# A change to a kernel

A Trainium2 kernel in raw Bass. Each change is traced through the code before it is run; then its result is given, and at the end why.

## The inputs

The reference program's inputs, by name, type and shape:

~~~text
x: float32 [12500, 16]
src: int32 [412500]
dst: int32 [412500]
edge_attr_8: float32 [412500, 8]
edge_weight: float32 [412500]
L0_gnn_W1: float32 [32, 16]
L0_gnn_b1: float32 [32]
L0_gnn_W2: float32 [16, 32]
L0_gnn_b2: float32 [16]
L1_gnn_node_enc_w0: float32 [16, 64]
L1_gnn_node_enc_b0: float32 [64]
L1_gnn_node_enc_w1: float32 [64, 64]
L1_gnn_node_enc_b1: float32 [64]
L1_gnn_node_enc_g: float32 [64]
L1_gnn_node_enc_beta: float32 [64]
L1_gnn_edge_enc_w0: float32 [8, 64]
L1_gnn_edge_enc_b0: float32 [64]
L1_gnn_edge_enc_w1: float32 [64, 64]
L1_gnn_edge_enc_b1: float32 [64]
L1_gnn_edge_enc_g: float32 [64]
L1_gnn_edge_enc_beta: float32 [64]
L1_gnn_edge_blk_w0: float32 [2, 192, 64]
L1_gnn_edge_blk_b0: float32 [2, 64]
L1_gnn_edge_blk_w1: float32 [2, 64, 64]
L1_gnn_edge_blk_b1: float32 [2, 64]
L1_gnn_edge_blk_g: float32 [2, 64]
L1_gnn_edge_blk_beta: float32 [2, 64]
L1_gnn_node_blk_w0: float32 [2, 128, 64]
L1_gnn_node_blk_b0: float32 [2, 64]
L1_gnn_node_blk_w1: float32 [2, 64, 64]
L1_gnn_node_blk_b1: float32 [2, 64]
L1_gnn_node_blk_g: float32 [2, 64]
L1_gnn_node_blk_beta: float32 [2, 64]
L1_gnn_dec_w0: float32 [64, 64]
L1_gnn_dec_b0: float32 [64]
L1_gnn_dec_w1: float32 [64, 16]
L1_gnn_dec_b1: float32 [16]
~~~

## The kernel

This version passes the check below. Parts that the changes do not touch are left out, as marked.

~~~python
import itertools
import concourse.bass as bass
from concourse import mybir
from contextlib import ExitStack
F32, I32, BF16, F16 = mybir.dt.float32, mybir.dt.int32, mybir.dt.bfloat16, mybir.dt.float16
ACT = mybir.ActivationFunctionType
ALU = mybir.AluOpType
AX = mybir.AxisListType
N = 12500
E = 412500
C = 98
NP = 128 * C
G = 8
# ... lines 14 to 22 left out
XP = 3
GL, GN = 14, 7
# ... lines 25 to 32 left out
class Mark:
    def __init__(self, sem):
        self.sem, self.base = sem, 0
    def __call__(self, n):
        return self.sem, self.base + n
# ... lines 38 to 41 left out
def build(nc, a, out):
    ctx = ExitStack()
    with ctx:
# ... lines 45 to 69 left out
        ps = [pair[i // 2][:, 512 * (i % 2):512 * (i % 2) + 512] for i in range(6)]
        psw = ctx.enter_context(nc.psum_tensor("psw", [128, 1024], F32))
        ident = sbuf(ctx, "ident", [128, 128])
        iow = sbuf(ctx, "iow", [128, 128])
        iop = sbuf(ctx, "iop", [128, 1])
# ... lines 75 to 85 left out
        e_w1 = [sbuf(ctx, f"e_w1_{i}", [128, 128]) for i in range(3)]
# ... lines 87 to 91 left out
        e_b0 = sbuf(ctx, "e_b0", [128, 1])
        zw = [sbuf(ctx, f"zw{i}", [128, 128]) for i in range(2)]
        gct = [sbuf(ctx, f"gct{i}", [128, 1]) for i in range(2)]
# ... lines 95 to 125 left out
        def newton(eng, y, v, t, m):
# ... lines 127 to 129 left out
            for _ in range(3):
# ... lines 131 to 135 left out
                last = eng.scalar_tensor_tensor(out=y, in0=m, scalar=1.5, in1=y, op0=ALU.add, op1=ALU.mult)
# ... lines 137 to 144 left out
        def tables():
            with ExitStack() as c:
# ... lines 147 to 227 left out
                def pool(eng):
# ... lines 229 to 232 left out
                    eng.iota(iowi[:, :], pattern=[[1, 128]], base=0, channel_multiplier=0).then_inc(g_made.sem, 1)
                    eng.iota(iopi[:, :], pattern=[[0, 1]], base=0, channel_multiplier=1).then_inc(g_made.sem, 1)
                    eng.iota(iogi[:, :], pattern=[[1, GN]], base=0, channel_multiplier=GN).then_inc(g_made.sem, 1)
                    eng.iota(ioti[:, :], pattern=[[128, NB]], base=0, channel_multiplier=1).then_inc(g_made.sem, 1)
                    eng.iota(ionn[:, :], pattern=[[1, 128]], base=0, channel_multiplier=128).then_inc(g_made.sem, 1)
# ... lines 238 to 255 left out
                def dve(eng):
# ... lines 257 to 282 left out
                    eng.tensor_tensor_scan(cum[:, :], one2[:, :], hist[:, :], 0.0, ALU.mult, ALU.add).then_inc(v_made.sem, 1)
# ... lines 284 to 303 left out
                    eng.tensor_tensor(gi[:, :], nn[:, :], cum[:, :], ALU.add).then_inc(v_made.sem, 1)
# ... lines 305 to 327 left out
                    eng.tensor_tensor_scan(runs[:, :], chain[:, :], into, 0.0, ALU.mult, ALU.add).then_inc(v_made.sem, 1)
# ... lines 329 to 341 left out
        def weights():
            with ExitStack() as c:
# ... lines 344 to 370 left out
                d_w, d_wa, d_x, d_dl, d_out = [mark(f"d_{n}") for n in ("w", "wa", "x", "dl", "out2")]
# ... lines 372 to 422 left out
                def act(eng):
                    warm(eng)
                    for i in range(2):
                        eng.dma_start(gct[i][0:64, :], colv(gsrc[i])).then_inc(d_wa.sem, 16)
                        eng.dma_start(gct[i][64:128, :], colv(gsrc[i])).then_inc(d_wa.sem, 16)
# ... lines 428 to 436 left out
                    eng.dma_start(e_b0[0:64, :], colv(a["L1_gnn_edge_enc_b0"])).then_inc(d_wa.sem, 16)
                    eng.dma_start(e_b0[64:128, :], colv(a["L1_gnn_edge_enc_b0"])).then_inc(d_wa.sem, 16)
# ... lines 439 to 478 left out
                def degrees(eng, first, end):
                    for n in range(first, end):
# ... lines 481 to 486 left out
                        eng.tensor_tensor(h, dst, bc(node, [128, DC, 128]), ALU.is_equal)
# ... lines 488 to 492 left out
                        eng.tensor_tensor(cv, cv, ad[:, :, 1:2], ALU.add)
# ... lines 494 to 496 left out
                        eng.tensor_tensor(dv, dv, ad[:, :, 0:1], ALU.add)
# ... lines 498 to 512 left out
                def row_of(eng, to, node):
                    eng.tensor_scalar(to[:, :], node, 1.0 / GL, -(GL - 1) / (2.0 * GL), ALU.mult, ALU.add)
                    eng.drain()
                    eng.tensor_scalar(to[:, :], to[:, :], ROUND, None, ALU.add)
                    eng.drain()
                    eng.tensor_scalar(to[:, :], to[:, :], -ROUND, None, ALU.add)
                    eng.drain()
                def dve(eng):
# ... lines 521 to 535 left out
                    eng.scalar_tensor_tensor(out=colT[:, :], in0=rown[:, :], scalar=-float(GL), in1=colT[:, :].bitcast(I32),
                                             op0=ALU.mult, op1=ALU.add)
# ... lines 538 to 540 left out
                    for i in range(6):
# ... lines 542 to 549 left out
                        diagonal(eng, e_w1[i] if i < 3 else n_w1[i - 3], w1t[i])
# ... lines 551 to 561 left out
                    eng.tensor_scalar(dg[:, :], dsum[:, :], 1.0, None, ALU.add)
# ... lines 563 to 576 left out
        def drive(eng, step, tail):
            for j in range(19):
                step(j, j // 8, j % 8)
            with eng.Fori(2, (NIST - 3) // 8) as i:
                for b in range(3, 11):
                    step(i * 8 + b, i, b)
            for j in range(NIST, NIST + tail):
                step(j, j // 8, j % 8)
        def turns(k, d):
            return (NIST - k + d - 1) // d
        def stage(j, off):
            return not isinstance(j, int) or 0 <= j - off < NIST
        def done(eng, sem, j, off):
            v = j - (off - 1)
            if not isinstance(v, int) or v > 0:
                eng.wait_ge(sem.sem, v + sem.base)
        def landed(eng, sems, n, i, b, off):
            d = len(sems)
            gen = i * (8 // d) + (b - off) // d
            if not isinstance(gen, int) or gen >= 0:
                m = sems[(b - off) % d]
                eng.wait_ge(m.sem, (gen + 1) * (16 * n) + m.base)
        def halves(eng, m, j, off, n):
            v = (j - off) * 2 + n
            if not isinstance(v, int) or v > 0:
                eng.wait_ge(m.sem, v + m.base)
# ... lines 603 to 605 left out
        def onehot(eng, P, columns, j):
            return eng.tensor_tensor(P[:, :, :], bc(columns.rearrange("p (o e) -> p o e", o=1), [128, G, 128]),
                                     bc(dlT[:, bass.ds(j * G, G)].rearrange("p (s o) -> p s o", o=1), [128, G, 128]),
                                     ALU.is_equal)
        L_BW, L_Z, L_PT, L_PRE = 2, 2, 3, 4
        v_p, p_seg, a_seg, a_h, p_pre, p_x, a_sq, v_ln, v_msg = [
            mark(f"e_{n}") for n in ("vp", "pseg", "aseg", "ah", "ppre", "px", "asq", "vln", "vmsg")]
        v_pt, p_rt, v_sum = [mark(f"e_{n}") for n in ("vpt", "prt", "vsum")]
        p_u, v_red, v_tab = [mark(f"e_{n}") for n in ("pu", "vred", "vtab")]
        p_pe, a_he, p_xe, a_sqe, v_lne, p_zt, a_zt = [
# ... lines 616 to 618 left out
        s_g, s_z, s_at, s_so, s_ro, s_dl, s_bw = [[mark(f"e_{n}{b}") for b in range(m)]
                                                  for n, m in (("g", 8), ("z", 4), ("at", 2), ("so", 2), ("ro", 2), ("dl", 2), ("bw", 4))]
# ... lines 621 to 628 left out
        def conv_loop(tag, table, blank=False):
            FG, GA = 16, G - XP
            L_GA, L_LN, L_SEG, L_ST = 3, 5, 6, 7
            held = ys[:, :, :]
            seg_rows = seg16_d.rearrange("w t f -> w (t f)")
            with ExitStack() as c:
                def many(name, shape, dt=F32, n=2):
                    return [sbuf(c, f"{tag}_{name}{b}", shape, dt) for b in range(n)]
                columns = ps[4][:, 0:128]
                ix = many("ix", [128, G], I32, n=8)
                gt = many("gt", [128, G, FG], n=8)
                P = many("P", [128, G, 128], BF16)
                R = many("R", [128, G, FG])
                sg = many("sg", [128, G * FG])
                Oh, dl = many("Oh", [128, GN, XP * 128], BF16), many("dl", [128, 2 * XP * 128], F16)
# ... lines 644 to 650 left out
                def sp(eng):
# ... lines 652 to 656 left out
                    def step(j, i, b):
                        if stage(j, 0) and b % 2 == 0:
                            h = (b // 2) % 2
                            done(eng, v_pt, j, 3)
                            settle(eng, s_m[0])
                            eng.dma_start(dl[h][:, :].rearrange("p (o e) -> p o e", o=2),
                                          hp_d[bass.ds(j, 2), :].partition_broadcast(128)).then_inc(s_dl[h].sem, 16)
                    drive(eng, step, 0)
                    if blank:
                        eng.wait_ge(*s_blank(32))
                def pool(eng):
                    def step(j, i, b):
                        if stage(j, L_GA):
                            k = (b - L_GA) % 8
                            done(eng, v_ix, j, L_GA)
                            done(eng, v_msg, j, L_GA + 8)
                            settle(eng, s_m[1])
                            for s in range(GA):
                                eng.indirect_dma_start(out=gt[k][:, s, :], out_offset=None, in_=table[:, :],
                                                       in_offset=bass.IndirectOffsetOnAxis(ap=ix[k][:, s:s + 1], axis=0),
                                                       ).then_inc(s_g[k].sem, 16)
                    drive(eng, step, L_GA)
                    gather_lasts(eng, seg16_d, FG)
                def dve(eng):
                    eng.tensor_copy(columns, iow[:, :])
# ... lines 682 to 685 left out
                    def chosen(j, k, k8):
                        done(eng, p_u, j, L_LN)
                        for t in range(XP):
                            last = eng.scalar_tensor_tensor(
                                out=own[:, t, :, :], in0=bc(iow[:, 0:GL].rearrange("p (f l) -> p f l", f=1), [128, FG, GL]),
                                scalar=colT[:, bass.ds((j - L_LN) * XP + t, 1)],
                                in1=near_out(k, t).rearrange("p (f l) -> p f l", l=GL), op0=ALU.is_equal, op1=ALU.mult)
# ... lines 693 to 704 left out
                    def step(j, i, b):
                        if stage(j, 0):
                            landed(eng, s_g, GA, i, b, 5)
                            eng.tensor_copy(ix[(b + 3) % 8][:, :], srcT[:, bass.ds((j + 3) * G, G)]).then_inc(v_ix.sem, 1)
                        if stage(j, L_PT):
                            t = b - L_PT
                            h = (t // 2) % 2
                            eng.wait_ge(s_dl[h].sem, (i * 2 + t // 4 + 1) * 16 + s_dl[h].base)
                            done(eng, p_u, j, L_PT + 2)
                            for g in range(GN):
                                last = eng.tensor_scalar(Oh[t % 2][:, g, :], dl[h][:, t % 2 * XP * 128:(t % 2 + 1) * XP * 128],
                                                         iog[:, g:g + 1], None, ALU.is_equal)
                            last.then_inc(v_pt.sem, 1)
                        if stage(j, L_LN):
                            k, k8 = (b - L_LN) % 2, (b - L_LN) % 8
                            chosen(j, k, k8)
                            done(eng, p_seg, j, L_LN + 2)
                            landed(eng, s_g, GA, i, b, L_LN)
                            eng.tensor_tensor(R[k][:, :, :], gt[k8][:, :, :],
                                              bc(ew[:, bass.ds((j - L_LN) * G, G)].rearrange("p (s o) -> p s o", o=1), [128, G, FG]),
                                              ALU.mult)
                            eng.drain()
                            message_parts(eng, k).then_inc(v_msg.sem, 1)
                            onehot(eng, P[k], columns, j - L_LN).then_inc(v_p.sem, 1)
                    drive(eng, step, L_LN)
# ... lines 730 to 741 left out
                def act(eng):
                    warm(eng)
                    def step(j, i, b):
                        if stage(j, L_SEG):
                            k = (b - L_SEG) % 2
                            done(eng, p_seg, j, L_SEG)
                            landed(eng, s_so, 1, i, b, L_SEG + 2)
                            eng.activation(sg[k][:, :], psw[:, 0:G * FG], ACT.Copy).then_inc(a_seg.sem, 1)
                        if stage(j, L_ST):
                            k = (b - L_ST) % 2
                            done(eng, a_seg, j, L_ST)
                            settle(eng, s_m[0])
                            eng.dma_start(seg_rows[:, bass.ds((j - L_ST) * (G * FG), G * FG)], sg[k][:, :]).then_inc(s_so[k].sem, 16)
                    drive(eng, step, L_ST)
                    for k in range(2):
                        eng.wait_ge(*s_so[k](16 * turns(k, 2)))
                def pe(eng):
                    eng.wait_ge(*v_tab(1))
                    def step(j, i, b):
                        if stage(j, L_PRE):
                            k = (b - L_PRE) % 2
                            done(eng, v_pt, j, L_PRE)
                            done(eng, v_red, j, L_PRE + 2)
                            for t in range(XP):
                                for g in range(GN):
                                    for n in range(3):
                                        last = eng.matmul(near_out(k, t), Oh[k][:, g, 128 * t:128 * t + 128],
                                                          part[n][:, g, :, :].rearrange("p f l -> p (f l)"),
                                                          start=g == 0 and n == 0 and t % 2 == 0, stop=g == GN - 1 and n == 2,
                                                          skip_group_check=True)
                            last.then_inc(p_u.sem, 1)
                        if stage(j, L_SEG):
                            k = (b - L_SEG) % 2
                            done(eng, v_p, j, L_SEG)
                            done(eng, v_msg, j, L_SEG)
                            done(eng, a_seg, j, L_SEG + 1)
                            for s in range(G):
                                t = SLOT_TILE[s]
                                for n in range(3):
                                    last = eng.matmul(psw[:, FG * t:FG * t + FG], P[k][:, s, :], Rp[k][:, s, n, :], start=n == 0, stop=n == 2)
                            last.then_inc(p_seg.sem, 1)
                    drive(eng, step, L_SEG)
                in_block(nc, {"gpsimd": pool, "vector": dve, "scalar": act, "tensor": pe, "sync": sp})
                for m in (v_p, p_seg, a_seg, v_pt, v_msg, p_u, v_red):
                    m.passed(NIST)
                v_ix.passed(NIST + 3)
                v_tab.passed(1)
                for k in range(8):
                    s_g[k].passed(16 * GA * turns(k, 8))
                for k in range(2):
                    s_so[k].passed(16 * turns(k, 2))
                    s_dl[k].passed(16 * ((NIT // 2 - k + 1) // 2))
# ... lines 794 to 802 stand in the diff
            w1, b1 = e_w1[blk + 1], blk + 1
            seg_rows = seg_d.rearrange("w t f -> w (t f)")
            with ExitStack() as c:
                def many(name, shape, dt=F32, n=2):
                    return [sbuf(c, f"{tag}_{name}{b}", shape, dt) for b in range(n)]
                columns = ps[4][:, 0:128] if enc else psw[:, 512:640]
                pre, xs_ = ([ps[0], ps[0]], [ps[2], ps[2]]) if enc else (ps[0:2], ps[2:4])
                ix = many("ix", [128, G], I32, n=8)
                gt = many("gt", [128, G, FG], n=8)
                P = many("P", [128, G, 128])
                sg = many("sg", [128, G * FS])
                hT = many("hT", [128, 512])
                ss, vv, yy, tt, mq = [sbuf(c, f"{tag}_{n}", [128, 2 * G]) for n in ("ss", "vv", "yy", "tt", "mq")]
                DZ = 8 if enc else 4
                zt = many("z", [128, 512], n=DZ)
                Pt, dl = many("Pt", [128, G * 128], BF16), many("dl", [128, 2 * G * 128], BF16)
                Bw = many("Bw", [128, G, 192], BF16, n=4)
                if enc:
                    sq = [sbuf(c, f"{tag}_sq", [128, G, 64])] * 2
                    rT = many("rT", [128, 512])
                    at = many("at", [16, 512])
                    RB = spare[:, 0:5120].rearrange("p (n s f) -> p n s f", s=G, f=64)
                    he, sqe = spare[:, 5120:5632], spare[:, 5632:6144].rearrange("p (s f) -> p s f", s=G)
                    R = [RB[:, 8 + k, :, :] for k in range(2)]
                else:
                    sq, R = many("sq", [128, G, 64]), [r[:, :, :] for r in many("R", [128, G, 64])]
                wide = 2 * G if enc else G
                def windows(eng, which, j, b, first):
                    k = (b - L_BW) % 4
                    done(eng, p_pre, j, L_BW + 4)
# ... lines 833 to 839 left out
                def sp(eng):
                    def step(j, i, b):
                        if stage(j, 0) and b % 2 == 0:
                            h = (b // 2) % 2
                            done(eng, v_pt, j, 3)
                            settle(eng, s_m[0])
                            eng.dma_start(dl[h][:, :], dl_d[bass.ds(j * (G * 128), 2 * G * 128)].partition_broadcast(128)
                                          ).then_inc(s_dl[h].sem, 16)
                        if stage(j, 0) and enc:
                            done(eng, p_pe, j, 2)
                            settle(eng, s_m[0])
                            eng.dma_start(at[b % 2][:, :], a["attr_t"][bass.ds(j, 1), :, :].rearrange("o p n -> p (o n)")
                                          ).then_inc(s_at[b % 2].sem, 16)
                        if stage(j, L_BW):
                            windows(eng, mybir.EngineType.SP, j, b, 0)
                    drive(eng, step, L_BW)
                def pool(eng):
                    def step(j, i, b):
                        if stage(j, L_GA):
                            k = (b - L_GA) % 8
                            done(eng, v_ix, j, L_GA)
                            done(eng, p_pre, j, L_GA + 8)
                            settle(eng, s_m[1])
                            for s in range(G):
                                eng.indirect_dma_start(out=gt[k][:, s, :], out_offset=None, in_=ta_d[:, :],
                                                       in_offset=bass.IndirectOffsetOnAxis(ap=ix[k][:, s:s + 1], axis=0),
                                                       ).then_inc(s_g[k].sem, 16)
                    drive(eng, step, L_GA)
                    gather_lasts(eng, seg_d, FS)
                def dve(eng):
                    eng.tensor_copy(columns, iow[:, :])
                    for k in range(3):
                        eng.tensor_copy(ix[k][:, :], srcT[:, k * G:k * G + G]).then_inc(v_ix.sem, 1)
                    eng.drain()
                    if enc:
                        eng.memset(ss[:, :], 1.0)
                        eng.tensor_tensor(e_be[1][:, :], e_be[1][:, :], e_be[0][:, :], ALU.add)
                        eng.drain()
                    else:
                        for k in range(C):
                            eng.scalar_tensor_tensor(out=AG[:, k, :], in0=e_be[2][:, :], scalar=cnt[:, k:k + 1],
                                                     in1=AG[:, k, :], op0=ALU.mult, op1=ALU.add)
# ... lines 882 to 913 stand in the diff
                            newton(eng, yy[:, 0:wide], vv[:, 0:wide], tt[:, 0:wide], mq[:, 0:wide])
                            eng.drain()
                        if stage(j, L_LN):
                            k = (b - L_LN) % 2
# ... lines 918 to 947 stand in the diff
                            done(eng, p_x, j, L_PRE + 2)
                            eng.activation(hT[k][:, :], pre[k][:, :], ACT.Silu).then_inc(a_h.sem, 1)
                        if stage(j, L_SEG):
                            k = (b - L_SEG) % 2
# ... lines 952 to 957 stand in the diff
                            settle(eng, s_m[0])
                            eng.dma_start(zt[k][:, :], e_d[bass.ds(j - L_Z, 1), :, :].rearrange("o p n -> p (o n)")).then_inc(s_z[k].sem, 16)
                        if stage(j, L_BW):
                            windows(eng, mybir.EngineType.Activation, j, b, 4)
                        if stage(j, L_ST):
                            k = (b - L_ST) % 2
                            done(eng, a_seg, j, L_ST)
                            settle(eng, s_m[0])
                            eng.dma_start(seg_rows[:, bass.ds((j - L_ST) * (G * FS), G * FS)], sg[k][:, :]).then_inc(s_so[k].sem, 16)
                        if stage(j, L_DONE) and enc:
                            k = (b - L_DONE) % 2
                            done(eng, v_sum, j, L_DONE)
# ... lines 970 to 975 stand in the diff
                    for k in range(2 if enc else 0):
                        eng.wait_ge(*s_ro[k](16 * turns(k, 2)))
                def pe(eng):
                    def layer(out, h, w, b):
                        for q in range(4):
                            eng.matmul(out[:, 128 * q:128 * q + 128], h[:, 128 * q:128 * q + 128], w[:, :],
                                       start=q == 0, stop=False, skip_group_check=True)
                        return eng.matmul(out[:, :], ones67[32 * b:32 * b + 3, :], e_b1[b], start=False, stop=True,
                                          skip_group_check=True)
                    def turned(out, rows):
                        for q in range(4):
                            last = eng.matmul(out[:, 128 * q:128 * q + 128], rows[:, 128 * q:128 * q + 128], ident[:, :],
                                              start=q == 0, stop=q == 3, is_transpose=True, skip_group_check=True)
                        return last
                    def step(j, i, b):
                        if stage(j, L_LN):
                            k = (b - L_LN) % 2
# ... lines 993 to 1002 stand in the diff
                            turned(ps[5], RB[:, (b - E_T) % 8, :, :].rearrange("p s f -> p (s f)")).then_inc(p_zt.sem, 1)
                        if enc and stage(j, E_PRE):
                            landed(eng, s_at, 1, i, b, E_PRE)
                            done(eng, a_he, j, E_PRE + 1)
                            eng.matmul(ps[1][:, :], e_w0[:, :], at[(b - E_PRE) % 2][:, :], start=True, stop=True,
                                       skip_group_check=True).then_inc(p_pe.sem, 1)
                        if stage(j, L_PRE):
                            k = (b - L_PRE) % 2
                            done(eng, a_h, j, PRE_X)
                            landed(eng, s_g, G, i, b, L_PRE)
                            rows = gt[(b - L_PRE) % 8][:, :, :].rearrange("p s f -> p (s f)")
                            for q in range(4):
                                eng.matmul(pre[k][:, 128 * q:128 * q + 128], rows[:, 128 * q:128 * q + 128],
                                           ident[:, :], start=q == 0, stop=False, is_transpose=True, skip_group_check=True)
                            landed(eng, s_bw, G, i, b, L_PRE)
                            done(eng, v_pt, j, L_PRE)
                            for q, n, h in itertools.product(range(4), range(3), range(2)):
                                t = SLOT_TILE[2 * q + h]
                                eng.matmul(pre[k][64 * h:64 * h + 64, 128 * q:128 * q + 128], Bw[(b - L_PRE) % 4][:, t, 64 * n:64 * n + 64],
                                           Pt[k][:, 128 * t:128 * t + 128], start=False, stop=False, skip_group_check=True)
                            if enc:
                                done(eng, a_zt, j, L_PRE)
                            else:
                                landed(eng, s_z, 1, i, b, L_PRE)
                            eng.matmul(pre[k][:, :], zw[blk][:, :], zt[(b - L_PRE) % DZ][:, :],
                                       start=False, stop=True, skip_group_check=True).then_inc(p_pre.sem, 1)
                        if stage(j, L_SEG):
                            k = (b - L_SEG) % 2
                            done(eng, v_p, j, L_SEG)
                            done(eng, v_ln, j, L_SEG)
                            done(eng, a_seg, j, L_SEG + 1)
                            z8 = (b - L_SEG) % 8
                            for s in range(G):
                                t = SLOT_TILE[s]
                                last = eng.matmul(psw[:, FS * t:FS * t + FS], P[k][:, s, :],
                                                  RB[:, z8:9 + k:8 + k - z8, s, :] if enc else R[k][:, s, :], start=True, stop=True)
                            last.then_inc(p_seg.sem, 1)
                            if enc:
# ... lines 1041 to 1046 stand in the diff
                    m.passed(NIST)
                for m in (p_pe, a_he, p_xe, a_sqe, v_lne, p_zt, a_zt, p_rt, v_sum) if enc else ():
                    m.passed(NIST)
                v_ix.passed(NIST + 3)
                for k in range(8):
                    s_g[k].passed(16 * G * turns(k, 8))
                for k in range(0 if enc else DZ):
                    s_z[k].passed(16 * turns(k, DZ))
                for k in range(4):
                    s_bw[k].passed(16 * G * turns(k, 4))
                for k in range(2):
                    s_so[k].passed(16 * turns(k, 2))
                    s_dl[k].passed(16 * ((NIT // 2 - k + 1) // 2))
                    if enc:
                        s_ro[k].passed(16 * turns(k, 2))
# ... lines 1062 to 1069 left out
        class Sums:
# ... lines 1071 to 1133 left out
            def dve(self, eng):
# ... lines 1135 to 1141 left out
                eng.tensor_tensor_scan(self.run[:, 1:NT], self.solo[:, 0:NT - 1], self.LT[:, 0:NT - 1], 0.0, ALU.mult, ALU.add
                                       ).then_inc(v_scan.sem, 1)
                eng.wait_ge(*s_first(32))
                for n, (g, m) in enumerate(LASTS):
                    eng.wait_ge(*p_lb(n + 1))
                    for i in range(m):
                        q = g + i
                        w = 128 if q < NB - 1 else NTL
                        last = eng.scalar_tensor_tensor(out=self.first[0:w, q, :], in0=ps[n % 6][0:w, FS * i:FS * i + FS],
                                                        scalar=goes[0:w, q:q + 1], in1=self.first[0:w, q, :], op0=ALU.mult, op1=ALU.add)
# ... lines 1152 to 1174 left out
        def norm16(eng, x, t1, st):
# ... lines 1176 to 1185 left out
            eng.tensor_scalar(st[1][:, :], st[0][:, :], 1.0 / 16, EPS, ALU.mult, ALU.add)
# ... lines 1187 to 1191 left out
        def conv1():
            with ExitStack() as c:
# ... lines 1194 to 1240 left out
                def act(eng):
                    warm(eng)
                    def go(s, n):
                        k, (g, m) = n % 2, GROUPS[n]
                        w, W = min(4, m), 128 * len(quarters(m))
                        if s == 1:
                            eng.wait_ge(*p_xt(n + 1))
                            need(eng, p_hid, n - 1)
                            eng.activation(xT[k][0:16 * w, 0:W], ps[k][0:16 * w, 0:W], ACT.Copy).then_inc(a_xt.sem, 1)
                        if s == 2:
                            eng.wait_ge(*p_hid(n + 1))
                            need(eng, p_y, n - 1)
                            eng.activation(hT[k][0:32 * w, 0:W], ps[2 + k][0:32 * w, 0:W], ACT.Relu,
                                           bias=g_b1[0:32 * w, 0:1]).then_inc(a_hid.sem, 1)
                    rounds(ORDER, BEHIND, go)
                def dve(eng):
# ... lines 1257 to 1259 left out
                    def go(s, n):
# ... lines 1261 to 1266 left out
                        if s == 0:
                            tv = tx[:, g:g + m, :]
                            eng.wait_ge(*landed_group(n))
                            eng.tensor_tensor(tv, tv, agg[:, g:g + m, :], ALU.add)
# ... lines 1271 to 1277 left out
        n_in, n_t, n_x, n_h, n_hid, n_mlp, n_sq, n_ss, n_rr, n_new, n_nt, n_nT, n_u, n_out, n_dec, n_fin, n_end, n_tb, n_cat = [
            mark(f"n_{n}") for n in ("in", "t", "x", "h", "hid", "mlp", "sq", "ss", "rr", "new", "nt", "nT", "u", "out", "dec", "fin", "end", "tb", "cat")]
        n_ab = [mark(f"n_ab{k}") for k in range(2)]
        def node_phase(tag, seg_d, w0, b0, stage_i, edges=None, nxt=None):
            with ExitStack() as c:
# ... lines 1283 to 1290 left out
                sq, nT, nw = two("sq", [128, 8, 64]), two("nT", [128, 512]), two("nw", [128, 8, 64])
# ... lines 1292 to 1296 left out
                ss, vv, yy, tt, mq = [sbuf(c, f"{tag}_{n}", [128, 16]) for n in ("ss", "vv", "yy", "tt", "mm")]
# ... lines 1298 to 1398 left out
                def act(eng):
                    warm(eng)
                    def go(s, n):
                        k, (g, m) = n % 2, GROUPS[n]
                        W = 64 * m
                        if s == 0 and not enc:
                            eng.wait_ge(*n_in(n + 1))
                            need(eng, n_t, n - 1)
                            for h in range(2):
                                last = eng.activation(cat[k][:, 0:m, 64 * h:64 * h + 64], NA[:, h, g:g + m, :], ACT.Copy)
                            last.then_inc(n_cat.sem, 1)
                        if s == 1:
                            eng.wait_ge(*n_t(n + 1))
                            need(eng, n_h, n - 1)
                            if enc:
                                K, w = min(64, 16 * m), 128 * ((m + 3) // 4)
                                eng.activation(xT[k][0:K, 0:w], ps[0][0:K, 0:w], ACT.Copy).then_inc(n_x.sem, 1)
                            else:
                                eng.activation(xT[k][:, 0:W], ps[0][:, 0:W], ACT.Copy)
                                eng.activation(xT[k][:, 512:512 + W], ps[1][:, 0:W], ACT.Copy).then_inc(n_x.sem, 1)
                        if s == 2:
                            eng.wait_ge(*n_h(n + 1))
                            need(eng, n_mlp, n - 1)
                            eng.activation(hT[k][:, 0:W], ps[2][:, 0:W], ACT.Silu, bias=b0[:, 0:1]).then_inc(n_hid.sem, 1)
                        if s == 3:
                            eng.wait_ge(*n_mlp(n + 1))
                            need(eng, n_ss, n - 1)
                            eng.activation(sq[k][:, 0:m, :], ps[3 + k][:, 0:W].rearrange("p (c f) -> p c f", f=64),
                                           ACT.Square).then_inc(n_sq.sem, 1)
                        if s == 5:
                            eng.wait_ge(*n_nt(n + 1))
                            need(eng, n_u, n - 1)
                            if not dec:
                                eng.activation(NN[:, g:g + m, :], nw[k][:, 0:m, :], ACT.Copy)
                            eng.activation(nT[k][:, 0:W], ps[5][:, 0:W], ACT.Copy).then_inc(n_nT.sem, 1)
                        if s == 6:
                            eng.wait_ge(*n_u(n + 1))
                            if dec:
                                need(eng, n_dec, n - 1)
                                eng.activation(d2[k][:, 0:W], psw[:, 0:W], ACT.Silu, bias=n_b0[3][:, 0:1]).then_inc(n_out.sem, 1)
                            else:
                                need(eng, n_ab[k], 32 * (n // 2))
                                eng.activation(AB[k][:, 0:m, :].rearrange("p c f -> p (c f)"), psw[:, 0:2 * W], ACT.Copy).then_inc(n_out.sem, 1)
                    rounds(ORDER, BEHIND, go)
                def dve(eng):
                    if enc:
                        eng.tensor_tensor(own[:, :, :], ys[:, :, :], b16(dis), ALU.mult)
                        eng.drain()
                        eng.tensor_tensor(own[:, :, :], own[:, :, :], bc(g_b2[:, :].rearrange("p (o f) -> p o f", o=1), [128, C, 16]), ALU.add)
                        eng.drain()
                        eng.tensor_tensor(own[:, :, :], own[:, :, :], xf[:, :, :], ALU.add)
                    if dec:
                        eng.tensor_tensor(xf[:, :, :], xf[:, :, :], bc(d_b1[:, :].rearrange("p (o f) -> p o f", o=1), [128, C, 16]), ALU.add)
# ... lines 1452 to 1457 left out
                    def convolved(n):
                        g, m = GROUPS[n][0], sum(m for _, m in GROUPS[n:n + 2])
                        av, xv, s16, v16, y16, t16, m16 = [agg[:, g:g + m, :], xf[:, g:g + m, :]] + [z[:, 0:m] for z in (ss, vv, yy, tt, mq)]
# ... lines 1461 to 1466 left out
                        eng.tensor_tensor(xv, av, own[:, g:g + m, :], ALU.add)
# ... lines 1468 to 1484 left out
                    def go(s, n):
# ... lines 1486 to 1489 left out
                        elif s == 0 and both:
# ... lines 1491 to 1497 left out
                            eng.tensor_tensor(sv, sv, av[:, :, 64:128], ALU.add).then_inc(n_in.sem, 1)
                        elif s == 0:
# ... lines 1500 to 1503 left out
                            eng.tensor_tensor(sv, sv, av, ALU.add).then_inc(n_in.sem, 1)
                        if s == 4:
# ... lines 1506 to 1511 left out
                            eng.reduce_sum(s8, sq[k][:, 0:m, :], axis=AX.X).then_inc(n_ss.sem, 1)
# ... lines 1513 to 1522 left out
                            if enc:
                                eng.tensor_tensor(new, rv, bb, ALU.add).then_inc(n_new.sem, 1)
                            else:
                                eng.tensor_tensor(rv, rv, bb, ALU.add)
                                eng.drain()
                                eng.tensor_tensor(new, nv, rv, ALU.add).then_inc(n_new.sem, 1)
# ... lines 1529 to 1539 left out
                        if s == 7 and dec:
                            eng.wait_ge(*n_dec(n + 1))
                            eng.tensor_tensor(xf[:, g:g + m, :], psw[:, 512:512 + 16 * m].rearrange("p (c f) -> p c f", f=16),
                                              xf[:, g:g + m, :], ALU.add).then_inc(n_fin.sem, 1)
# ... lines 1544 to 1563 left out
def kernel(**inputs):
# ... lines 1565 to 1585 left out
    base, last = dst[0::128], dst[127::128]
# ... lines 1587 to 1607 left out
~~~

## The check

Each version is built for the chip and then run in the instruction-level simulator with its race detector on. The run must end, and the outputs must be finite and agree with the reference within bounds. A version can fail by a data race, a semaphore race, a deadlock, NaN or inf, wrong values, a read of memory that it has not written, or a refusal by the build. The simulator fills memory that was never written with NaN and refuses most reads of bytes that still belong to an earlier tile.

## Change 1, to the kernel above

~~~diff
--- before.py
+++ after.py
@@ -794,9 +794,10 @@
         def block_loop(tag, blk, seg_d):
             enc = blk == 0
             FG, FS = 64, 128 if blk == 0 else 64
-            L_GA, L_LN, L_SEG = 2, 6, 8
+            L_GA, L_LN, L_SEG = 2, 7 if enc else 6, 8
+            L_PT, L_PRE = (4, 5) if enc else (3, 4)
             L_ST = L_SUM = L_SEG + 1
-            E_PRE, E_LN, E_T = 1, 2, 3
+            E_PRE, E_LN, E_V, E_T = 1, 2, 3, 4
             L_DONE = L_SUM + 1 if enc else L_ST
             LN_X = L_LN + 1 if enc else L_LN + 2
             PRE_X = L_PRE + 1 if enc else L_PRE + 2
@@ -882,32 +883,31 @@
                     def scaled(out, x, y):
                         return eng.tensor_tensor(out, x.rearrange("p (s f) -> p s f", s=G),
                                                  bc(y.rearrange("p (s o) -> p s o", o=1), [128, G, 64]), ALU.mult)
+                    def expansion(j, i, b):
+                        t = b - L_PT
+                        h = (t // 2) % 2
+                        done(eng, p_pre, j, L_PT + 2)
+                        eng.wait_ge(s_dl[h].sem, (i * 2 + t // 4 + 1) * 16 + s_dl[h].base)
+                        eng.tensor_scalar(Pt[t % 2][:, :], dl[h][:, t % 2 * G * 128:(t % 2 + 1) * G * 128], iop[:, 0:1], None,
+                                          ALU.is_equal).then_inc(v_pt.sem, 1)
+                    def sums_onehot(j, b):
+                        done(eng, p_seg, j, L_LN + 2)
+                        onehot(eng, P[(b - L_LN) % 2], columns, j - L_LN).then_inc(v_p.sem, 1)
                     def step(j, i, b):
                         if stage(j, 0):
                             landed(eng, s_g, G, i, b, 5)
                             eng.tensor_copy(ix[(b + 3) % 8][:, :], srcT[:, bass.ds((j + 3) * G, G)]).then_inc(v_ix.sem, 1)
-                        if enc and stage(j, L_SUM):
-                            k = (b - L_SUM) % 2
-                            done(eng, p_rt, j, L_SUM)
-                            landed(eng, s_ro, 1, i, b, L_SUM + 2)
-                            eng.scalar_tensor_tensor(out=rT[k][:, :], in0=ps[5][:, :], scalar=gct[1][:, 0:1], in1=zt[(b - L_SUM) % DZ][:, :],
-                                                     op0=ALU.mult, op1=ALU.add).then_inc(v_sum.sem, 1)
-                        if stage(j, L_PT):
-                            t = b - L_PT
-                            h = (t // 2) % 2
-                            done(eng, p_pre, j, L_PT + 2)
-                            eng.wait_ge(s_dl[h].sem, (i * 2 + t // 4 + 1) * 16 + s_dl[h].base)
-                            eng.tensor_scalar(Pt[t % 2][:, :], dl[h][:, t % 2 * G * 128:(t % 2 + 1) * G * 128], iop[:, 0:1], None,
-                                              ALU.is_equal).then_inc(v_pt.sem, 1)
+                        if not enc and stage(j, L_PT):
+                            expansion(j, i, b)
+                        if not enc and stage(j, L_LN):
+                            sums_onehot(j, b)
                         if stage(j, L_LN):
-                            done(eng, p_seg, j, L_LN + 2)
-                            onehot(eng, P[(b - L_LN) % 2], columns, j - L_LN).then_inc(v_p.sem, 1)
                             done(eng, a_sq, j, L_LN)
                             eng.reduce_sum(ss[:, 0:G], sq[(b - L_LN) % 2][:, :, :], axis=AX.X)
-                        if enc and stage(j, E_LN):
-                            done(eng, a_sqe, j, E_LN)
+                        if enc and stage(j, E_V):
+                            done(eng, a_sqe, j, E_V)
                             eng.reduce_sum(ss[:, G:2 * G], sqe, axis=AX.X)
-                        if stage(j, L_LN) or enc and stage(j, E_LN):
+                        if stage(j, L_LN) or enc and stage(j, E_V):
                             eng.drain()
                             eng.tensor_scalar(vv[:, 0:wide], ss[:, 0:wide], 1.0 / 64, EPS, ALU.mult, ALU.add)
                             eng.drain()
@@ -918,30 +918,23 @@
                             if enc:
                                 done(eng, p_rt, j, L_LN + 2)
                             scaled(R[k], xs_[k][:, :], yy[:, 0:G]).then_inc(v_ln.sem, 1)
-                        if enc and stage(j, E_LN):
-                            done(eng, p_seg, j, E_LN + 8)
-                            scaled(RB[:, (b - E_LN) % 8, :, :], ps[3][:, :], yy[:, G:2 * G]).then_inc(v_lne.sem, 1)
+                        if enc and stage(j, E_V):
+                            done(eng, p_seg, j, E_V + 8)
+                            scaled(RB[:, (b - E_V) % 8, :, :], ps[3][:, :], yy[:, G:2 * G]).then_inc(v_lne.sem, 1)
+                        if enc and stage(j, L_LN):
+                            sums_onehot(j, b)
+                        if enc and stage(j, L_SUM):
+                            k = (b - L_SUM) % 2
+                            done(eng, p_rt, j, L_SUM)
+                            landed(eng, s_ro, 1, i, b, L_SUM + 2)
+                            eng.scalar_tensor_tensor(out=rT[k][:, :], in0=ps[5][:, :], scalar=gct[1][:, 0:1], in1=zt[(b - L_SUM) % DZ][:, :],
+                                                     op0=ALU.mult, op1=ALU.add).then_inc(v_sum.sem, 1)
+                        if enc and stage(j, L_PT):
+                            expansion(j, i, b)
                     drive(eng, step, L_SUM if enc else L_LN)
                 def act(eng):
                     warm(eng)
-                    def step(j, i, b):
-                        if stage(j, L_LN):
-                            k = (b - L_LN) % 2
-                            done(eng, p_x, j, L_LN)
-                            done(eng, v_ln, j, LN_X)
-                            eng.activation(sq[k][:, :, :].rearrange("p s f -> p (s f)"), xs_[k][:, :], ACT.Square).then_inc(a_sq.sem, 1)
-                        if enc and stage(j, E_LN):
-                            done(eng, p_xe, j, E_LN)
-                            done(eng, v_lne, j, E_LN + 1)
-                            eng.activation(sqe.rearrange("p s f -> p (s f)"), ps[3][:, :], ACT.Square).then_inc(a_sqe.sem, 1)
-                        if enc and stage(j, E_T):
-                            done(eng, p_zt, j, E_T)
-                            done(eng, v_sum, j, E_T + DZ)
-                            eng.activation(zt[(b - E_T) % DZ][:, :], ps[5][:, :], ACT.Copy, scale=gct[0][:, 0:1]).then_inc(a_zt.sem, 1)
-                        if enc and stage(j, E_PRE):
-                            done(eng, p_pe, j, E_PRE)
-                            done(eng, p_xe, j, E_PRE + 1)
-                            eng.activation(he, ps[1][:, :], ACT.Silu, bias=e_b0[:, 0:1]).then_inc(a_he.sem, 1)
+                    def hidden_and_sums(j, i, b):
                         if stage(j, L_PRE):
                             k = (b - L_PRE) % 2
                             done(eng, p_pre, j, L_PRE)
@@ -952,6 +945,18 @@
                             done(eng, p_seg, j, L_SEG)
                             landed(eng, s_so, 1, i, b, L_SEG + 2)
                             eng.activation(sg[k][:, :], psw[:, 0:G * FS], ACT.Copy).then_inc(a_seg.sem, 1)
+                    def step(j, i, b):
+                        if stage(j, L_LN):
+                            k = (b - L_LN) % 2
+                            done(eng, p_x, j, L_LN)
+                            done(eng, v_ln, j, LN_X)
+                            eng.activation(sq[k][:, :, :].rearrange("p s f -> p (s f)"), xs_[k][:, :], ACT.Square).then_inc(a_sq.sem, 1)
+                        if enc and stage(j, E_T):
+                            done(eng, p_zt, j, E_T)
+                            done(eng, v_sum, j, E_T + DZ)
+                            eng.activation(zt[(b - E_T) % DZ][:, :], ps[5][:, :], ACT.Copy, scale=gct[0][:, 0:1]).then_inc(a_zt.sem, 1)
+                        if not enc:
+                            hidden_and_sums(j, i, b)
                         if stage(j, L_Z) and not enc:
                             k = (b - L_Z) % DZ
                             done(eng, p_pre, j, L_Z + DZ)
@@ -970,6 +975,16 @@
                             settle(eng, s_m[0])
                             eng.dma_start(e_d[bass.ds(j - L_DONE, 1), :, :].rearrange("o p n -> p (o n)"), rT[k][:, :]
                                           ).then_inc(s_ro[k].sem, 16)
+                        if enc:
+                            hidden_and_sums(j, i, b)
+                        if enc and stage(j, E_LN):
+                            done(eng, p_xe, j, E_LN)
+                            done(eng, v_lne, j, E_LN + 1)
+                            eng.activation(sqe.rearrange("p s f -> p (s f)"), ps[3][:, :], ACT.Square).then_inc(a_sqe.sem, 1)
+                        if enc and stage(j, E_PRE):
+                            done(eng, p_pe, j, E_PRE)
+                            done(eng, p_xe, j, E_PRE + 1)
+                            eng.activation(he, ps[1][:, :], ACT.Silu, bias=e_b0[:, 0:1]).then_inc(a_he.sem, 1)
                     drive(eng, step, L_DONE)
                     for k in range(2):
                         eng.wait_ge(*s_so[k](16 * turns(k, 2)))
@@ -993,10 +1008,6 @@
                             done(eng, a_h, j, L_LN)
                             done(eng, v_ln, j, LN_X)
                             layer(xs_[k], hT[k], w1, b1).then_inc(p_x.sem, 1)
-                        if enc and stage(j, E_LN):
-                            done(eng, a_he, j, E_LN)
-                            done(eng, v_lne, j, E_LN + 1)
-                            layer(ps[3], he, e_w1[0], 0).then_inc(p_xe.sem, 1)
                         if enc and stage(j, E_T):
                             done(eng, v_lne, j, E_T)
                             done(eng, v_sum, j, L_SUM)
@@ -1041,6 +1052,10 @@
                                 done(eng, a_zt, j if stage(j, E_T) else NIST - 1 + E_T, E_T)
                                 done(eng, v_sum, j, L_SUM)
                                 turned(ps[5], R[k].rearrange("p s f -> p (s f)")).then_inc(p_rt.sem, 1)
+                        if enc and stage(j, E_LN):
+                            done(eng, a_he, j, E_LN)
+                            done(eng, v_lne, j, E_LN + 1)
+                            layer(ps[3], he, e_w1[0], 0).then_inc(p_xe.sem, 1)
                     drive(eng, step, L_SEG)
                 in_block(nc, {"gpsimd": pool, "vector": dve, "scalar": act, "tensor": pe, "sync": sp})
                 for m in (v_p, p_seg, a_seg, a_h, p_pre, p_x, a_sq, v_ln, v_pt):
~~~

### Trace

1. The hunks in order.
 - Constants: for enc, L_LN 6→7, new local L_PT=4 and L_PRE=5, new E_V=3, E_T 3→4. Hence PRE_X=6, LN_X=8, L_SEG=8, L_SUM=9, L_DONE=10. With enc false, L_PT=3, L_PRE=4, L_LN=6 as before.
 - DVE, first part: `expansion` (Pt, dl, v_pt) and `sums_onehot` (P, v_p) become functions. In enc they and the v_sum block (ps[5], zt, rT) leave the front of the step, and the edge reduce uses E_V.
 - DVE, second part: edge `scaled` into RB at E_V, then sums_onehot, v_sum, expansion at the end.
 - ACT: `hidden_and_sums` (hT, a_h, sg, a_seg) moves after the stores in enc; edge Square (sqe) and Silu (he) move last.
 - PE: the edge layer into ps[3] moves from the front to the end of the step.

2. Do the new names reach every user? `L_PT, L_PRE` become locals at the top of `block_loop`, before the nested functions. `conv_loop` keeps the outer 3 and 4. The enc-false path runs `expansion`, `sums_onehot` and `hidden_and_sums` at their old places, so that path is unaltered.

3. Ring indices at L_PT=4. Tile T is j-4. At j=4: t=0, h=0, wait (0+0+1)*16. In the loop at i=2, b=3 (j=19): t=-1, h=(-1//2)%2=1, count (4-1+1)*16=64; T=15 is generation 15//4=3 of slot 1, so 4 loads, 64. SP reloads dl[h] at even j after `done(eng, v_pt, j, 3)`, value j-2, which covers tile j-3, the second of the old pair. Pt[t%2] is rewritten after p_pre of tile j-6, its previous reader. All agree.

4. Rings fed by L_PRE=5. Bw has four slots: tile j-2 is loaded after `done(eng, p_pre, j, L_BW + 4)`, covering tile j-6. gt has eight: tile j-2 after p_pre of j-10. ps[0] is single: PE waits `done(eng, a_h, j, PRE_X)`, covering tile j-6, read by ACT in step j-1. hT[k] for tile j-5 is written after p_x of j-7, the same slot's last reader. These close.

5. Edge chain. At step j PE writes ps[3] for tile j-2 after `done(eng, v_lne, j, E_LN + 1)`, covering j-3. ACT squares it after p_xe of j-2. DVE reduces sqe one step later: E_V=3 waits a_sqe of that tile. Is single-buffered sqe overwritten before the reduce? ACT's Square of tile j-2 waits v_lne of j-3, which DVE raises after that reduce and after reading ps[3]. So both sqe and the bank are held. he for tile j-1 is written after p_xe of j-2. RB slot (j-3)%8 is rewritten after p_seg of j-11, eight tiles back, and read by the transpose at E_T after v_lne of j-4. First trips: j=2 layer and square of tile 0, j=3 scaled, j=4 transpose.

6. Newton takes `wide`=16 columns. At j=3 only E_V is active, but `eng.memset(ss[:, :], 1.0)` covers the node half until j=7. In the tail the edge half is stale yet finite, and its result is not used. The reduce-to-vv and yy-to-scaled dependencies keep their drains, needed because the Trainium skill's Vector page says the pipeline flush alone does not make a same-engine read-after-write safe.

7. R[k] loses a preceding wait: `sums_onehot` with its p_seg wait, now of j-9, used to stand before `scaled(R[k], ...)`, now it stands after. May DVE overwrite R while the sum matmuls still read it? R[k] of tile j-9 is read by the p_seg matmuls, then by `turned(ps[5], R[k]...)`. DVE still waits `done(eng, p_rt, j, L_LN + 2)`, tile j-9, raised by the later transpose. The Trainium skill's TensorE page states that matmuls start and complete in program order, so p_rt implies the earlier reads ended. P[k] itself is still written after p_seg of j-9.

8. zt and ps[5]. zt slot (j-4)%8 is written after `done(eng, v_sum, j, E_T + DZ)`, tile j-12, same slot. Its readers are PE at step T+5 (after a_zt) and DVE at T+9. DVE gets its order from p_rt, since PE waited a_zt before that transpose. On ps[5], PE at step j waits v_sum of j-9 before the zt transpose, then a_zt of j-4 before the rt transpose; in the tail the count is NIST-1+4-3=NIST. ACT and DVE reads of this bank therefore alternate with PE writes, which closes the bank-collision question.

9. Deadlock: several DVE signals are now late in step j and PE waits on them in step j. DVE step j needs a_sq of j-7 (ACT's first item, after p_x of j-7), a_sqe of j-3 (ACT step j-1), p_rt, p_seg of j-9 (PE step j-1), and p_pre of j-6 (PE step j-1). PE raises p_x of j-7 as its first item, needing a_h of j-7 (ACT step j-2) and v_ln of j-8 (DVE step j-1). So DVE can finish step j while PE stands at E_T waiting for v_sum.

10. A tighter chain is `at`. SP at even s waits v_pt of s-3, now raised at the end of DVE step s+1, and only then loads `at` for tile s, which PE needs at E_PRE in step s+1. By step 9, DVE step s+1 needs from PE step s+1 only p_x, which precedes E_PRE. PE's E_PRE thus stalls, but no cycle forms. SP's other waits at step s (p_pe of s-2, windows on p_pre of s-6) are older.

11. ACT in step j: square, zt copy (p_zt, from PE after DVE's v_sum), windows, stores, `rT` store after v_sum of j-10, hidden (p_pre of j-5), sums (p_seg of j-8). PE's SEG needs v_p and v_ln of j-8, both DVE step j-1, plus a_zt, which ACT issued earlier in the step. ACT's end items wait p_xe of j-2, raised at PE's end, which needs a_he of j-2 (ACT step j-1) and v_lne of j-3 (DVE step j). ACT's first item of j+1 follows. The graph stays forward.

12. Semaphore reuse. Gather j+3's s_g increments follow v_ix raised after DVE's wait for j-5 on that slot, and p_pre raised after PE's wait. s_dl, s_at, s_bw and s_ro are gated likewise by v_pt, p_pe, p_pre and v_sum, each raised after the waiting engine passed. Trip totals stay NIST, since every stage lies below its driver's tail (PE 8, DVE 9, ACT 10).

13. Left-out lines (833-839, 948-951, `settle`) are not altered in the text. No operand shape, dtype or buffer size changes. The riskiest change is R[k] rewritten ahead of the p_seg wait, closed by `done(eng, p_rt, j, L_LN + 2)`; next is the SP/DVE/PE chain of step 10. The forecast is that the check is passed.

Verdict before the run: it passes the check (chance of passing: 88 in 100).

### Result

The version failed with a data race.

~~~text
PsumBankConflict: PSUM bank conflict (core 0): PE WRITE(pair2) and the earlier Activation READ(pair2) both use PSUM bank 5, partitions 0-31, and nothing orders them: the earlier instruction is Activation instruction #1792 and engine PE is only synchronized with Activation instructions through #1791.
Prior Instruction I-15461 : ACT Activation wait:S[e_pzt]>=1 out=[dt.float32@s0_z0_set:[[512, 128], [1, 512]]] in=[dt.float32@pair2_set+512:[[1024, 128], [1, 512]], 0, dt.float32@gct0_set:[[1, 128], [1, 1]], 0] func=ActivationFunctionType.Copy  update:S[e_azt]++1
Current Instruction I-16923 :  PE Matmult wait:S[e_vlne]>=2 out=[dt.float32@pair2_set+512:[[1024, 128], [1, 128]]] in=[dt.float32@ident_set:[[128, 128], [1, 128]], dt.float32@NA_set+6784:[[12544, 128], [1, 128]]] start_tensor_calc=True stop_tensor_calc=False is_transpose=True tile_size=(128, 128) tile_position=(0, 0) 
~~~

## Trying a fix

PE's matmul with `wait:S[e_vlne]>=2` is the first part of tile 1's zt transpose, step 5 with E_T=4. The earlier ACT #1792, which updates e_azt, is tile 0's `ACT.Copy` out of ps[5] in step 4. At step 5 the v_sum wait has count 5-8, so none is emitted. PE's latest a_he wait, in step 4, covers tile 2, raised at the end of ACT step 3: instruction #1791. Before the change, that wait stood ahead of the zt transpose and he followed the zt copy, so it covered the copy; the change moved the layer last and E_T to 4. Step 8's a_zt wait before the rt transpose starts only at step 8, and the one in L_PRE comes after the overwrite, so steps 5 to 8 are exposed. The zt transpose needs a_zt of tile j-5 before it writes, which is a wait at E_T + 1. The printed ps[0] to ps[3] and psw rings each have such a wait.

~~~diff
--- before.py
+++ after.py
@@ -1010,4 +1010,5 @@
                             layer(xs_[k], hT[k], w1, b1).then_inc(p_x.sem, 1)
                         if enc and stage(j, E_T):
+                            done(eng, a_zt, j, E_T + 1)
                             done(eng, v_lne, j, E_T)
                             done(eng, v_sum, j, L_SUM)
~~~

The new count is j-4: none at step 4, one at step 5, and at most NIST-1 at the last zt transpose. Each ACT copy then ends before PE overwrites the bank, in the fill as well. ACT raises that count in step j-1, from PE work of step j-1 or older, so no cycle arises; the next a_zt increment follows this step's p_zt. No space changes. What remains is a second fill fault that this one hid, which the recount does not show. Chance of passing: 88 in 100.

The patched version passed the check.

The run confirms that one wait for `a_zt` of tile j-5 closes the conflict and that no second fault hid behind it; the patched version was not run on a chip. It is a cure. From j=9 on it repeats what the `a_zt` wait before the previous step's rt transpose already gives, so it adds order only at steps 5 to 8. All moves of the change stay, and no overlap that was legal is given up.

## Why change 1 failed

The Trainium skill's PSUM page gives the rule: two engines on one bank and quadrant at once raise `PSUM_COLLISION` and can corrupt data. In the passing kernel `ps[5]` was protected in the fill only by a wait meant for `he`: `done(eng, a_he, j, E_LN)` at the front of the step, through ACT's issue order. A chip is exposed whenever the two accesses overlap (not run).

The trace in hindsight. Step 8 went wrong: "ACT and DVE reads of this bank therefore alternate with PE writes, which closes the bank-collision question." Both waits it cites, `v_sum` of j-9 and `a_zt` of j-4 before the rt transpose, were taken at a general j. The step counted the second for the tail but neither for its first trips: one waits for nothing before j=9, and the other is absent before j=8, while the zt transposes start at j=4.

Step 1 recorded that the PE edge layer moves to the end, but no step asked what else the waits that moved with it had ordered; step 11 names `a_he` and `v_lne` there only to rule out a deadlock. Step 5 followed the layer only through `ps[3]`, `he`, `sqe` and `RB`. Step 13 then named R[k] as the riskiest change.

Two slips did no harm. Step 13 calls lines 948-951 left out, though they are printed. Step 12 puts every stage below its driver's tail, though `L_SEG`, `L_SUM` and `L_DONE` equal theirs, which still gives NIST trips.

To carry over. When a block moves later on an in-order queue, check which unrelated buffers its waits had ordered through the signalling engine's issue order. Then count the remaining waits at the first reuse of each of those buffers, PSUM banks included, before the later stages of the pipeline begin.
